# A change to a kernel

A Trainium2 kernel in Tile for eight cores. Each change is traced through the code before it is run; then its result is given, and at the end why.

## The inputs

From the reference program:

~~~python
kernel_name = 'mk_cond_resid_d1_seqx_r2_b8e4bc'
_drawn_inputs = setup_float32
def setup_float32(seed: int=0):
    np.random.seed(seed)
    _w = jnp.asarray
    def _rec_inputs():
        import jax
        import jax.numpy as jnp
        _rk = jax.random.key(0)
        x = 7.22e-05 + 1 * jax.random.normal(jax.random.fold_in(_rk, 1), (128, 128, 512), jnp.float32)
        _lenS = 128 - jax.random.randint(jax.random.fold_in(_rk, 7), (128,), 0, max(1, 128 // 4) + 1, jnp.int32)
        _lenS2 = 128 - jax.random.randint(jax.random.fold_in(_rk, 8), (128,), 0, max(1, 128 // 4) + 1, jnp.int32)
        cond_8 = jax.random.uniform(jax.random.fold_in(_rk, 11), (128, 8), jnp.float32, 0.0, 0.999837)
        return (x, cond_8)
    x, cond_8 = _rec_inputs()
    def _L0_cond_setup():
        import jax, jax.numpy as jnp
        import numpy as np
        key = jax.random.key(0)
        k1, k2, k3, k4, k5 = jax.random.split(key, 5)
        B, N, T, O, G = (32, 128, 512, 512, 8)
        x = jax.random.normal(k1, (B, N, T), dtype=jnp.float32)
        y = jax.random.uniform(k2, (B, G), dtype=jnp.float32)
        weight = jax.random.normal(k3, (G, O, T), dtype=jnp.float32) * (1.0 / np.sqrt(T))
        mask = jax.random.uniform(k4, (O, T), dtype=jnp.float32)
        bias = jax.random.normal(k5, (O,), dtype=jnp.float32)
        return {'x': x, 'y': y, 'weight': weight, 'mask': mask, 'bias': bias}
    _L0_cond_all = _L0_cond_setup()
    _L0_cond_in = {k: v for k, v in _L0_cond_all.items() if k in ('weight', 'mask', 'bias')}
    del _L0_cond_all
    return {'x': x, 'cond_8': cond_8, 'L0_cond_weight': _L0_cond_in['weight'], 'L0_cond_mask': _L0_cond_in['mask'], 'L0_cond_bias': _L0_cond_in['bias']}
def setup_float32(seed=0):
    import zlib
    import numpy as np
    out = dict(_drawn_inputs(seed))
    spreads = {}
    factors = {}
    for name, (base, spread) in spreads.items():
        noise = np.random.default_rng([zlib.crc32(name.encode()), seed]).standard_normal(out[name].shape)
        drawn = base * np.exp(spread * noise) if base else spread * noise
        out[name] = jnp.asarray(drawn.astype(out[name].dtype))
    for name, factor in factors.items():
        out[name] = (out[name] * factor).astype(out[name].dtype)
    return out
def setup_inputs():
    return {k: jnp.asarray(v).astype(jnp.bfloat16) for k, v in setup_float32(0).items()}
~~~

## The kernel

This version passes the check below.

~~~python
import numpy as np
import ml_dtypes
from concourse import mybir
from concourse.libnrt import get_dma_mask_from_physical
from concourse.replica_groups import CoreAddress, logical_to_physical_core_id
BF = mybir.dt.bfloat16
F32 = mybir.dt.float32
MULT = mybir.AluOpType.mult
ADD = mybir.AluOpType.add
PE, ACT, DVE, POOL, SP = (
    mybir.EngineType.PE,
    mybir.EngineType.Activation,
    mybir.EngineType.DVE,
    mybir.EngineType.Pool,
    mybir.EngineType.SP,
)
def input_shard_spec():
    return {
        "x": (("core_a", "core_b", "hbm"), None, None),
        "cond_8": (("core_a", "core_b", "hbm"), None),
    }
def _phys(arm, rank):
    return logical_to_physical_core_id(arm.logical - arm.logical % 8 + rank, arm.node_id_4)
def _consts():
    c = np.zeros((128, 144), np.float32)
    c[:, :128] = np.eye(128)
    for p in range(128):
        c[p, 128 + p // 8] = 1.0
    return c.astype(ml_dtypes.bfloat16)
def kernel(tc, ins, outs):
    nc = tc.nc
    x, y, w = ins["x"], ins["cond_8"], ins["L0_cond_weight"]
    mask, bias, out = ins["L0_cond_mask"], ins["L0_cond_bias"], outs[0]
    cdram = nc.inline_tensor(_consts(), name="consts")
    with (
        tc.sbuf_pool(name="keep", bufs=1) as keep,
        tc.sbuf_pool(name="wbp", bufs=6) as wbp,
        tc.psum_pool(name="pf", bufs=4) as pf,
        tc.psum_pool(name="po", bufs=3) as po,
        tc.psum_pool(name="pt", bufs=1) as pt,
    ):
        recv = keep.tile([128, 7, 8, 1024], BF, name="recv")
        cst = keep.tile([128, 144], BF, name="cst")
        ysb = keep.tile([16, 8], BF, name="ysb")
        brow = keep.tile([1, 512], BF, name="brow")
        ones = keep.tile([1, 128], BF, name="ones")
        yrep = keep.tile([16, 16, 8], BF, name="yrep")
        ybd = keep.tile([128, 16, 16], BF, name="ybd")
        bsb = keep.tile([128, 512], BF, name="bsb")
        xs = [[keep.tile([128, 4, 256], BF, name=f"x{u}{h}") for h in range(2)] for u in range(4)]
        xt = [keep.tile([128, 4, 4, 128], BF, name=f"xt{u}") for u in range(4)]
        wq = [keep.tile([128, 8, 512], BF, name=f"w{q}") for q in range(4)]
        mt = [keep.tile([128, 4, 128], BF, name=f"mt{q}") for q in range(4)]
        ident, delta = cst[:, :128], cst[:, 128:144]
        mraw = [xt[2][:, 0:2].rearrange("p (s w) b n -> p s w (b n)", w=1), xt[3][:, :, 2:4, :].rearrange("p (s w) b n -> p s w (b n)", w=2)]
        shared = [recv[:], wq[2][:], wq[3][:]]
        with (
            tc.manual_schedule(engines={PE, ACT, DVE, POOL, SP}),
            tc.collective(replica_groups=[list(range(8))], shared_outs=shared, sems=24) as cc,
        ):
            def load_x(u, b0=0, b1=4, queue=nc.sync):
                for h in range(2):
                    queue.dma_start(
                        out=xs[u][h][:, b0:b1, :],
                        in_=x[4 * u + b0 : 4 * u + b1, :, 256 * h : 256 * h + 256].rearrange("b n o -> n b o"),
                    )
            def load_m(h, queue=nc.sync):
                for s in range(2):
                    o = 256 * h + 128 * s
                    queue.dma_start(
                        out=mraw[h][:, s], in_=mask[o : o + 128, :].rearrange("p (w t) -> p w t", w=h + 1)
                    )
            def load_w(q, c0=0, c1=8, queue=nc.sync):
                queue.dma_start(
                    out=wq[q][:, c0:c1, :].rearrange("p c t -> p (c t)"),
                    in_=w[:, 128 * q : 128 * q + 128, :].rearrange("g (j c) t -> j g c t", c=8)[:, :, c0:c1, :]
                    .rearrange("j g c t -> j g (c t)"),
                )
            def push(arm, out_ap, in_ap, sem):
                root = _phys(arm, 0)
                cc.remote_dma(
                    out_ap,
                    in_ap,
                    remote_sem=sem,
                    pid=CoreAddress.from_physical(root).pnc,
                    routing_id=arm.pa.rid,
                    dma_engine_mask=get_dma_mask_from_physical(arm.pa.phys, root),
                )
            def engines(arm, rank):
                return bin(get_dma_mask_from_physical(_phys(arm, rank), _phys(arm, 0))).count("1")
            def weights():
                return wbp.tile([128, 4, 4, 128], BF, name="wb")
            def bank():
                return pf.tile([128, 512], F32, name="fp")
            nc.gpsimd.memset(ones[:], 1.0)
            nc.sync.dma_start(out=cst[:], in_=cdram[:])
            load_w(0, 0, 4)
            nc.sync.dma_start(out=ysb[:], in_=y[:])
            load_m(0)
            nc.sync.dma_start(out=brow[:], in_=bias[:].unsqueeze(0))
            load_x(0, 0, 2)
            load_w(0, 4, 8)
            load_w(1, 0, 6)
            load_w(1, 6, 8)
            load_x(0, 2, 4)
            load_x(1)
            load_x(2)
            zero = weights()
            nc.vector.memset(zero[:, 0], 0.0)
            wp = bank()
            for _ in range(9):
                nc.tensor.matmul(
                    wp[:],
                    zero[:, 0, 0, :],
                    zero[:, 0].rearrange("p b o -> p (b o)"),
                    start=True,
                    stop=True,
                    skip_group_check=True,
                )
            yp = po.tile([128, 512], F32, name="op")
            nc.vector.tensor_copy(yrep[:], ysb[:].unsqueeze(1).to_broadcast([16, 16, 8]))
            nc.tensor.matmul(
                yp[:, :16], yrep[:].rearrange("b j g -> b (j g)"), ident[:16, :16], start=True, stop=True
            )
            nc.vector.tensor_tensor(
                out=ybd[:],
                in0=yp[:, :16].unsqueeze(2).to_broadcast([128, 16, 16]),
                in1=delta.unsqueeze(1).to_broadcast([128, 16, 16]),
                op=MULT,
            )
            def mask_t(h):
                p = pt.tile([128, 1024], BF, name="tp")
                for s in range(2):
                    for t in range(4):
                        nc.tensor.transpose(
                            p[:, (4 * s + t) * 128 : (4 * s + t) * 128 + 128],
                            mraw[h][:, s, t * (h + 1) // 4, 128 * (t % (4 // (h + 1))) : 128 * (t % (4 // (h + 1))) + 128],
                            ident,
                        )
                for s in range(2):
                    nc.scalar.copy(mt[2 * h + s][:].rearrange("p t o -> p (t o)"), p[:, 512 * s : 512 * s + 512])
            def bias_rows():
                p = po.tile([128, 512], F32, name="op")
                nc.tensor.matmul(p[:], ones[:], brow[:], start=True, stop=True)
                nc.vector.tensor_copy(bsb[:], p[:])
            def x_t(u, pairs=(0, 1)):
                for pair in pairs:
                    p = pt.tile([128, 1024], BF, name="tp")
                    for t in range(4):
                        for bb in range(2):
                            nc.tensor.transpose(
                                p[:, (2 * t + bb) * 128 : (2 * t + bb) * 128 + 128],
                                xs[u][t // 2][:, 2 * pair + bb, 128 * (t % 2) : 128 * (t % 2) + 128],
                                ident,
                            )
                    nc.scalar.copy(
                        xt[u][:, :, 2 * pair : 2 * pair + 2, :],
                        p[:].rearrange("p (t b n) -> p t b n", t=4, b=2),
                    )
            def add_bias(u, h, b0=0, b1=4):
                nc.gpsimd.tensor_tensor(
                    out=xs[u][h][:, b0:b1, :],
                    in0=xs[u][h][:, b0:b1, :],
                    in1=bsb[:, 256 * h : 256 * h + 256].unsqueeze(1).to_broadcast([128, b1 - b0, 256]),
                    op=ADD,
                )
            def form_mm(p, u, q, t, c0=0, c1=8):
                pv = p[:].rearrange("p (b j c) -> p c b j", b=4, c=8)
                for c in range(c0, c1):
                    nc.tensor.matmul(
                        pv[:, c],
                        wq[q][:, c, 128 * t : 128 * t + 128],
                        ybd[:, 4 * u : 4 * u + 4, :],
                        start=True,
                        stop=True,
                        skip_group_check=True,
                    )
            def form_out(ps, wb, q, b0=0, b1=4, ts=(0, 1, 2, 3)):
                def parts(t):
                    return (
                        wb[:, t, b0:b1, :],
                        ps[t][:].rearrange("p (b o) -> p b o", b=4)[:, b0:b1, :],
                        mt[q][:, t, :].unsqueeze(1).to_broadcast([128, b1 - b0, 128]),
                    )
                for t in ts[1::2]:
                    dst, src, _ = parts(t)
                    nc.scalar.copy(dst, src)
                for t in ts[::2]:
                    dst, src, msk = parts(t)
                    nc.vector.tensor_tensor(out=dst, in0=src, in1=msk, op=MULT)
            def form_end(wb, q, b0=0, b1=4):
                nc.vector.tensor_tensor(
                    out=wb[:, 1::2, b0:b1, :],
                    in0=wb[:, 1::2, b0:b1, :],
                    in1=mt[q][:, 1::2, :].unsqueeze(2).to_broadcast([128, 2, b1 - b0, 128]),
                    op=MULT,
                )
            def main_mm(u, q, wb, b0=0, b1=4):
                p = po.tile([128, 512], F32, name="op")
                for b in range(b0, b1):
                    for i, t in enumerate((0, 2, 1, 3)):
                        nc.tensor.matmul(
                            p[:, 128 * b : 128 * b + 128],
                            xt[u][:, t, b, :],
                            wb[:, t, b, :],
                            start=i == 0,
                            stop=i == 3,
                            skip_group_check=True,
                        )
                return p
            def main_out(p, u, q, b0=0, b1=4):
                h, s = q // 2, q % 2
                xv = xs[u][h][:, b0:b1, 128 * s : 128 * s + 128]
                pv = p[:].rearrange("p (b o) -> p b o", b=4)[:, b0:b1, :]
                nc.vector.tensor_tensor(out=xv, in0=pv, in1=xv, op=ADD)
            def main(u, q, wb, b0=0, b1=4):
                main_out(main_mm(u, q, wb, b0, b1), u, q, b0, b1)
            slots = {}
            def ship(u, h, near=(0, 4), far=(0, 4)):
                i = len(slots)
                slots[i] = None
                k = 4 * h + u
                def slot(rank, span):
                    return recv[:, rank - 1, k, 256 * span[0] : 256 * span[1]]
                for arm in tc.SwitchCoreId([POOL, SP], n=128):
                    rank = arm.logical % 8
                    if rank:
                        span = far if rank > 3 else near
                        if span:
                            push(
                                arm,
                                slot(rank, span),
                                xs[u][h][:, span[0] : span[1], :].rearrange("n b o -> n (b o)"),
                                cc.sems[2 * i + (rank > 3)],
                            )
                        flat = [wq[q][:].rearrange("p c t -> p (c t)") for q in range(4)]
                        if i in (5, 6) and rank == 1:
                            push(arm, flat[i - 3], flat[i - 3], cc.sems[17 + i])
                        if i in (3, 5):
                            load_w(2 + i // 5, queue=nc.gpsimd)
                    else:
                        if i == 0:
                            cc.wait_entry_barrier(synchronizes=shared)
                        if i in (5, 6):
                            cc.wait_inc(cc.sems[17 + i], engines(arm, 1), acquire=[wq[i - 3][:]])
                        for j, (span, peers) in enumerate(((near, range(1, 4)), (far, range(4, 8)))):
                            if span:
                                cc.wait_inc(
                                    cc.sems[2 * i + j],
                                    sum(engines(arm, r) for r in peers),
                                    acquire=[slot(r, span) for r in peers],
                                )
                        for r in range(8):
                            span = far if r > 3 else near
                            if not span:
                                continue
                            b0, b1 = span
                            first = 16 * r + 4 * u
                            nc.sync.dma_start(
                                out=out[first + b0 : first + b1, :, 256 * h : 256 * h + 256].rearrange("b n o -> n b o"),
                                in_=slot(r, span).rearrange("n (b o) -> n b o", o=256) if r else xs[u][h][:, b0:b1, :],
                            )
            mask_t(0)
            wa, wc = weights(), weights()
            ps = [bank() for _ in range(4)]
            for t in range(4):
                form_mm(ps[t], 0, 0, t, 0, 4)
            bias_rows()
            x_t(0, (0,))
            add_bias(0, 0, 0, 2)
            for t in range(4):
                form_mm(ps[t], 0, 0, t, 4, 8)
            form_out(ps, wa, 0)
            wb = weights()
            ps1 = {t: bank() for t in (0, 1)}
            for t in (0, 1):
                form_mm(ps1[t], 1, 0, t)
            form_out(ps1, wb, 0, ts=(0, 1))
            form_end(wa, 0)
            ps = [bank() for _ in range(4)]
            for t in range(4):
                form_mm(ps[t], 0, 1, t, 0, 6)
            for t in range(4):
                form_mm(ps[t], 0, 1, t, 6, 8)
            form_out(ps, wc, 1, 0, 2)
            form_end(wc, 1, 0, 2)
            main(0, 0, wa, 0, 2)
            x_t(0, (1,))
            add_bias(0, 0, 2, 4)
            main(0, 1, wc, 0, 2)
            ship(0, 0, (0, 2), (0, 2))
            load_x(3, queue=nc.gpsimd)
            load_m(1, queue=nc.gpsimd)
            form_out(ps, wc, 1, 2, 4)
            form_end(wc, 1, 2, 4)
            main(0, 0, wa, 2, 4)
            x_t(1, (0,))
            add_bias(1, 0, 0, 2)
            main(0, 1, wc, 2, 4)
            ship(0, 0, (2, 4), (2, 4))
            def form_all(u, q):
                wb = weights()
                ps = [bank() for _ in range(4)]
                for t in range(4):
                    form_mm(ps[t], u, q, t)
                form_out(ps, wb, q)
                return wb
            ps1.update({t: bank() for t in (2, 3)})
            for t in (2, 3):
                form_mm(ps1[t], 1, 0, t)
            form_out(ps1, wb, 0, ts=(2, 3))
            form_end(wb, 0)
            x_t(1, (1,))
            add_bias(1, 0, 2, 4)
            for u in (1, 2, 3):
                if u > 1:
                    wb = form_all(u, 0)
                    form_end(wb, 0)
                    x_t(u, (1,))
                    add_bias(u, 0, 2, 4)
                wb1 = form_all(u, 1)
                form_end(wb1, 1)
                p0 = main_mm(u, 0, wb)
                if u == 3:
                    main_out(p0, u, 0)
                    main(u, 1, wb1)
                    ship(u, 0)
                    continue
                x_t(u + 1, (0,))
                add_bias(u + 1, 0, 0, 2)
                p1 = [main_mm(u, 1, wb1, b0, b0 + 2) for b0 in (0, 2)]
                for i in range(2):
                    main_out(p0, u, 0, 2 * i, 2 * i + 2)
                    main_out(p1[i], u, 1, 2 * i, 2 * i + 2)
                    ship(u, 0, (2 * i, 2 * i + 2), (0, 4) if i else None)
                if u == 2:
                    mask_t(1)
            prev = None
            for u in range(4):
                add_bias(u, 1)
                for q in (2, 3):
                    wb = form_all(u, q)
                    form_end(wb, q)
                    if prev:
                        main(*prev)
                        if prev[1] == 3:
                            ship(prev[0], 1)
                    prev = (u, q, wb)
            main(*prev)
            ship(3, 1)
~~~

## The check

Each version is built for the chip and then run in the instruction-level simulator with its race detector on. The run must end, and the outputs must be finite and agree with the reference within bounds. A version can fail by a data race, a semaphore race, a deadlock, NaN or inf, wrong values, a read of memory that it has not written, or a refusal by the build. The simulator fills memory that was never written with NaN and refuses most reads of bytes that still belong to an earlier tile. Tile gives a tile its slot at its first write; tiles of one tag take their slots in the order in which the code first writes them, while other ready work may be reordered; a deadlock over slots is found when the kernel is built.

## Change 1, to the kernel above

~~~diff
--- before.py
+++ after.py
@@ -56,7 +56,7 @@
         shared = [recv[:], wq[2][:], wq[3][:]]
         with (
             tc.manual_schedule(engines={PE, ACT, DVE, POOL, SP}),
-            tc.collective(replica_groups=[list(range(8))], shared_outs=shared, sems=24) as cc,
+            tc.collective(replica_groups=[list(range(8))], shared_outs=shared, sems=9) as cc,
         ):
             def load_x(u, b0=0, b1=4, queue=nc.sync):
                 for h in range(2):
@@ -216,49 +216,34 @@
             def main(u, q, wb, b0=0, b1=4):
                 main_out(main_mm(u, q, wb, b0, b1), u, q, b0, b1)
             slots = {}
-            def ship(u, h, near=(0, 4), far=(0, 4)):
+            def ship(u, h, b0=0, b1=4):
                 i = len(slots)
                 slots[i] = None
                 k = 4 * h + u
-                def slot(rank, span):
-                    return recv[:, rank - 1, k, 256 * span[0] : 256 * span[1]]
+                def slot(rank):
+                    return recv[:, rank - 1, k, 256 * b0 : 256 * b1]
                 for arm in tc.SwitchCoreId([POOL, SP], n=128):
                     rank = arm.logical % 8
                     if rank:
-                        span = far if rank > 3 else near
-                        if span:
-                            push(
-                                arm,
-                                slot(rank, span),
-                                xs[u][h][:, span[0] : span[1], :].rearrange("n b o -> n (b o)"),
-                                cc.sems[2 * i + (rank > 3)],
-                            )
+                        src = xs[u][h][:, b0:b1, :].rearrange("n b o -> n (b o)")
+                        push(arm, slot(rank), src, cc.sems[rank - 1])
                         flat = [wq[q][:].rearrange("p c t -> p (c t)") for q in range(4)]
-                        if i in (5, 6) and rank == 1:
-                            push(arm, flat[i - 3], flat[i - 3], cc.sems[17 + i])
-                        if i in (3, 5):
-                            load_w(2 + i // 5, queue=nc.gpsimd)
+                        if i in (3, 4) and rank == 1:
+                            push(arm, flat[i - 1], flat[i - 1], cc.sems[9 - 5 + i])
+                        if i in (2, 3):
+                            load_w(i, queue=nc.gpsimd)
                     else:
                         if i == 0:
                             cc.wait_entry_barrier(synchronizes=shared)
-                        if i in (5, 6):
-                            cc.wait_inc(cc.sems[17 + i], engines(arm, 1), acquire=[wq[i - 3][:]])
-                        for j, (span, peers) in enumerate(((near, range(1, 4)), (far, range(4, 8)))):
-                            if span:
-                                cc.wait_inc(
-                                    cc.sems[2 * i + j],
-                                    sum(engines(arm, r) for r in peers),
-                                    acquire=[slot(r, span) for r in peers],
-                                )
-                        for r in range(8):
-                            span = far if r > 3 else near
-                            if not span:
-                                continue
-                            b0, b1 = span
+                        if i in (3, 4):
+                            cc.wait_inc(cc.sems[9 - 5 + i], engines(arm, 1), acquire=[wq[i - 1][:]])
+                        for r in range(1, 8):
+                            cc.wait_inc(cc.sems[r - 1], engines(arm, r), acquire=[slot(r)])
+                        for r in ([0] * (1 - h) + [1, 2, 4, 3, 5, 6, 7] + [0] * h):
                             first = 16 * r + 4 * u
                             nc.sync.dma_start(
                                 out=out[first + b0 : first + b1, :, 256 * h : 256 * h + 256].rearrange("b n o -> n b o"),
-                                in_=slot(r, span).rearrange("n (b o) -> n b o", o=256) if r else xs[u][h][:, b0:b1, :],
+                                in_=slot(r).rearrange("n (b o) -> n b o", o=256) if r else xs[u][h][:, b0:b1, :],
                             )
             mask_t(0)
             wa, wc = weights(), weights()
@@ -288,16 +273,16 @@
             x_t(0, (1,))
             add_bias(0, 0, 2, 4)
             main(0, 1, wc, 0, 2)
-            ship(0, 0, (0, 2), (0, 2))
-            load_x(3, queue=nc.gpsimd)
-            load_m(1, queue=nc.gpsimd)
+            ship(0, 0, 0, 2)
             form_out(ps, wc, 1, 2, 4)
             form_end(wc, 1, 2, 4)
             main(0, 0, wa, 2, 4)
             x_t(1, (0,))
             add_bias(1, 0, 0, 2)
             main(0, 1, wc, 2, 4)
-            ship(0, 0, (2, 4), (2, 4))
+            ship(0, 0, 2, 4)
+            load_x(3, queue=nc.gpsimd)
+            load_m(1, queue=nc.gpsimd)
             def form_all(u, q):
                 wb = weights()
                 ps = [bank() for _ in range(4)]
@@ -321,18 +306,12 @@
                 wb1 = form_all(u, 1)
                 form_end(wb1, 1)
                 p0 = main_mm(u, 0, wb)
-                if u == 3:
-                    main_out(p0, u, 0)
-                    main(u, 1, wb1)
-                    ship(u, 0)
-                    continue
-                x_t(u + 1, (0,))
-                add_bias(u + 1, 0, 0, 2)
-                p1 = [main_mm(u, 1, wb1, b0, b0 + 2) for b0 in (0, 2)]
-                for i in range(2):
-                    main_out(p0, u, 0, 2 * i, 2 * i + 2)
-                    main_out(p1[i], u, 1, 2 * i, 2 * i + 2)
-                    ship(u, 0, (2 * i, 2 * i + 2), (0, 4) if i else None)
+                main_out(p0, u, 0)
+                if u < 3:
+                    x_t(u + 1, (0,))
+                    add_bias(u + 1, 0, 0, 2)
+                main(u, 1, wb1)
+                ship(u, 0)
                 if u == 2:
                     mask_t(1)
             prev = None
~~~

### Trace

1. The diff, in order.
 - `sems=24` becomes `sems=9`: collective semaphores only.
 - `ship` takes `b0, b1` instead of two spans. Peer data now increments `cc.sems[rank - 1]`, the weight hand-over uses `cc.sems[9 - 5 + i]`, and the root waits peer by peer. It touches `recv`, `wq[2]`, `wq[3]` and `out`.
 - The weight loads move to ships 2 and 3, and the pushes of weights to ships 3 and 4.
 - `load_x(3)` and `load_m(1)` move behind the second `ship`. They touch `xs[3]` and `xt[3][:, :, 2:4]`.
 - The loop over u = 1..3 drops the split of `main_mm(u, 1)` and of the ships. It touches tag "op" and `xs[u][0]`.

2. Ship numbers. Calls with h = 0: u=0 twice (i = 0, 1), u=1 (2), u=2 (3), u=3 (4). Calls with h = 1: u=0..3 (5 to 8). That makes nine ships. Peer indices are `rank - 1` = 0..6, and weight indices are 9-5+3 = 7 and 9-5+4 = 8. All lie inside nine semaphores, and no weight semaphore coincides with a peer semaphore.

3. Are the slots right? At i=0, `slot(1)` is `recv[:, 0, 0, 0:512]`; at i=1, `recv[:, 0, 0, 512:1024]`. At i=4, k=3, full width; at i=8, k=7. No two ships of one rank share bytes. Each source reshapes to `(b1-b0)*256` columns, the slot's width. The output row `first = 16r + 4u` with `b0` added covers 16 rows per rank over u, and the two `h` values cover both halves. The root order list has r=0 once for either h: `[0]*(1-h)` or `[0]*h`. Every output block is written once.

4. Are the weights on time? On non-root ranks `load_w(2)` is issued at i=2 and `load_w(3)` at i=3. Rank 1 pushes `flat[2]` at i=3 and `flat[3]` at i=4; both read tracked tiles, so the load precedes the push. The root acquires `wq[2]` at i=3 and `wq[3]` at i=4. Their first matmuls are `form_all(0, 2)` and `form_all(0, 3)`, after ship 4. The root's write-before-read is covered by those acquires, each on a semaphore with a single push.

5. Moved loads. `xs[3]` is first read by `x_t(3, (0,))` in the trip u=2, after the new place of `load_x(3)`. `mraw[1]` is a view of `xt[3][:, :, 2:4]`; `mask_t(1)` reads it at the end of trip u=2. In the same trip `x_t(3, (0,))` writes only `xt[3][:, :, 0:2]`. The upper half is overwritten by `x_t(3, (1,))` in trip u=3, after `mask_t(1)`. The overlay stays in order.

6. PSUM tags. In trip u=1, `p0` takes one "op" slot, `main_out(p0, u, 0)` drains it, and `main(u, 1, wb1)` takes another. At most two are live of three, fewer than before. `mask_t(1)` and `x_t` use the single "tp" slot one after another, each drained by its `nc.scalar.copy`. The "fp" allocation is unchanged, including early `ps1`.

7. Does the ship read finished `xs`? `main(u, 1, wb1)` writes columns 128:256 and `main_out(p0, u, 0)` columns 0:128 of `xs[u][0]`, both before `ship(u, 0)`. Bias is added before in both halves of b: `add_bias(u, 0, 0, 2)` in the previous trip and `(2, 4)` in this one. That closes.

8. Now the peer semaphores. Rank 1 issues nine pushes naming `cc.sems[0]`, at i = 0 to 8. The old text used `cc.sems[2 * i + (rank > 3)]`, so each index belonged to one ship and one wait for the sum of its contributors. The new root wait is `cc.wait_inc(cc.sems[r - 1], engines(arm, r), acquire=[slot(r)])`, met nine times on one semaphore. With E = `engines(arm, 1)`, the thresholds in effect are E, 2E, ..., 9E.

9. Can an increment of push 1 meet the wait of push 0? The two pushes read disjoint halves of `xs[0][0]` and write disjoint halves of the slot, so no data dependency holds push 1 until push 0 lands. Rank 1 has no wait between them on `cc.sems[0]`, and the root sends nothing back. Compute between the ships makes an overlap less likely in time but orders nothing against remote completion.

10. What does E count? It is the number of set bits in the engine mask, so the code expects a push to post one increment per engine. The mask values are not printed. If E = 1, strongly ordered increments of one engine keep order. If E = 2, engine A may post for push 0 and push 1 while engine B still moves push 0: the value is 2, the wait for 2 passes, and `slot(1)` is read with part of it not landed. The Trainium skill's DMA page states exactly this: two DMAs in flight sharing one semaphore can let the earlier wait pass, because engines finish independently. It asks for one semaphore per in-flight slot.

11. Does anything close it? The explicit `wait_entry_barrier` stands only at i=0, in the root's arm, ahead of its `wait_inc` calls. The root's store reads the slot only after the wait, which is the wait in doubt. Per-rank semaphores separate senders, not successive ships of one sender. No printed line supplies a credit or acknowledgement.

12. Weighing. Indices, overlays, weights and PSUM close. What stays open is that waits on `cc.sems[rank - 1]` can be met by the following ship's increments whenever a mask has more than one engine, which the `count("1")` suggests. A detector would name the shared semaphore before the resulting stale slot. The forecast is a semaphore race; the doubt is the unseen mask width and how the detector treats ordered pushes from one sender.

Verdict before the run: it fails with a semaphore race (chance of passing: 35 in 100).

### Result

The version failed with a semaphore race.

~~~text
concourse.bass_interp.WorkerRaceCondition: Worker process crashed during simulation: 1 (exit code 1)
Worker 1 raised bass_rust.SemaphoreRace: SP (I-24557) waits for semaphore $101 collective_0_88 >= 16, which can be met by core 1 (I-358) (incremented it to 16) and also by core 1 (I-1244) (incremented it to 48): on hardware the wait may pass after either.
~~~

## Trying a fix

Steps 8 to 10 found it: `$101` is one peer semaphore of rank 1, with E = 16. SP's wait for 16 belongs to ship 0; the first increment, to 16, meets it, and the one to 48, likely ship 2's push, meets it too. Each ship needs its own counts.

~~~diff
--- before.py
+++ after.py
@@ -57,5 +57,5 @@
         with (
             tc.manual_schedule(engines={PE, ACT, DVE, POOL, SP}),
-            tc.collective(replica_groups=[list(range(8))], shared_outs=shared, sems=9) as cc,
+            tc.collective(replica_groups=[list(range(8))], shared_outs=shared, sems=20) as cc,
         ):
             def load_x(u, b0=0, b1=4, queue=nc.sync):
@@ -227,8 +227,8 @@
                     if rank:
                         src = xs[u][h][:, b0:b1, :].rearrange("n b o -> n (b o)")
-                        push(arm, slot(rank), src, cc.sems[rank - 1])
+                        push(arm, slot(rank), src, cc.sems[2 * i + (rank > 3)])
                         flat = [wq[q][:].rearrange("p c t -> p (c t)") for q in range(4)]
                         if i in (3, 4) and rank == 1:
-                            push(arm, flat[i - 1], flat[i - 1], cc.sems[9 - 5 + i])
+                            push(arm, flat[i - 1], flat[i - 1], cc.sems[20 - 5 + i])
                         if i in (2, 3):
                             load_w(i, queue=nc.gpsimd)
@@ -237,7 +237,11 @@
                             cc.wait_entry_barrier(synchronizes=shared)
                         if i in (3, 4):
-                            cc.wait_inc(cc.sems[9 - 5 + i], engines(arm, 1), acquire=[wq[i - 1][:]])
-                        for r in range(1, 8):
-                            cc.wait_inc(cc.sems[r - 1], engines(arm, r), acquire=[slot(r)])
+                            cc.wait_inc(cc.sems[20 - 5 + i], engines(arm, 1), acquire=[wq[i - 1][:]])
+                        for j, peers in enumerate((range(1, 4), range(4, 8))):
+                            cc.wait_inc(
+                                cc.sems[2 * i + j],
+                                sum(engines(arm, r) for r in peers),
+                                acquire=[slot(r) for r in peers],
+                            )
                         for r in ([0] * (1 - h) + [1, 2, 4, 3, 5, 6, 7] + [0] * h):
                             first = 16 * r + 4 * u
~~~

Nine ships use semaphores 0 to 17, one for ranks 1 to 3 and one for ranks 4 to 7 of each ship; the weights use 18 and 19. Each has one wait, for the sum of all its pushes, so no later push can meet it. Twenty stays below the 24 that passed. The nine-ship order, earlier weight pushes and moved loads remain and close by the trace. A second fault hidden behind the first is the remaining risk. Chance of passing: 88 in 100.

The patched version passed the check.

The run confirms that 18 data semaphores, two per ship, and two for the weights pass the check; it was not run on a chip. The patch cures the fault, since each semaphore now has one wait for the sum of all its pushes. It gives up the change's nine semaphores and its waits per peer: a store from one peer's slot now waits for its whole group, ranks 1 to 3 or 4 to 7. The try's "earlier weight pushes" are earlier in ship number only: the pushes of `wq[2]` and `wq[3]` still go with the last ship of u = 2 and with the ship of u = 3, as in the first kernel. No hunk was tested alone.

## Why change 1 failed

The deciding rule: a remote increment that a wait did not count must be ordered after that wait, or after the increments that it counted. The wait call only declares a count, and nothing from the root holds rank 1's later pushes behind the store that waits. Nor does anything order them after all the increments of the first push: these come from several DMA engines, and nothing is ordered across engines.

The first kernel kept ships apart with `2 * i + (rank > 3)`. The message says that on hardware the wait may pass after either increment, and the hazard of step 10 is then a slot read before all of it has landed. The failure on record is the checker's report; no stale value was shown.

The trace in hindsight. The forecast before the first run was right; steps 8 and 9 decided it: nine pushes on one semaphore, with nothing between them.

Step 7 is false for u = 1: "`add_bias(u, 0, 0, 2)` in the previous trip and `(2, 4)` in this one". Both `add_bias(1, 0, 0, 2)` and `add_bias(1, 0, 2, 4)` stand before the loop. The bias still precedes the ship.

Step 10 left E open because the mask is not printed; the wait for 16 in the message gives E = 16, so the mask has sixteen engines and the condition in step 12 is met. The message names a whole later increment and not a mix of two pushes, but both come from the missing order. The patched version passed with the new ship numbers, moved loads and PSUM use in place, so no second fault showed there.

To carry over. When a change lets remote pushes that different waits count share a semaphore, check that something orders the increments of each later push after the receiver's wait for the earlier one, or after the increments which that wait counts; otherwise give each ship its own semaphore, with one wait for all the pushes that count on it.
